# A change to a kernel

A Trainium2 kernel in raw Bass for eight cores. Each change is traced through the code before it is run; then its result is given, and at the end why.

## The inputs

From the reference program:

~~~python
kernel_name = 'mk_recurrent_d1_jaxref_1024_73f9ab'
def setup_inputs(seed: int = 0):
    np.random.seed(seed)
    _w = jnp.asarray
    def _L0_attn_setup():
        import jax, jax.numpy as jnp
        import numpy as np
        BS, L, D, N = (4, 2048, 1024, 16)
        key = jax.random.key(seed)
        ks = jax.random.split(key, 8)
        s = 1.0 / np.sqrt(D)
        x = jax.random.normal(ks[0], (BS, L, D), dtype=jnp.float32)
        W1 = jax.random.uniform(ks[1], (D, D), jnp.float32, -s, s)
        b1 = jax.random.uniform(ks[2], (D,), jnp.float32, -s, s)
        W2 = jax.random.uniform(ks[3], (D, N), jnp.float32, -s, s)
        b2 = jax.random.uniform(ks[4], (N,), jnp.float32, -s, s)
        W3 = jax.random.uniform(ks[5], (D, N), jnp.float32, -s, s)
        b3 = jax.random.uniform(ks[6], (N,), jnp.float32, -s, s)
        A = jax.random.normal(ks[7], (D, N), jnp.float32) * np.sqrt(2.0 / (D + N))
        return {'x': x, 'W1': W1, 'b1': b1, 'W2': W2, 'b2': b2, 'W3': W3, 'b3': b3, 'A': A}
    _L0_attn_in = _L0_attn_setup()
    def _L0_ffn_setup():
        import jax, jax.numpy as jnp
        import numpy as np
        IN_FEATURES = 1024
        ACT_BITS = 4
        def _hadamard(size: int) -> np.ndarray:
            h = np.array([[1.0]], dtype=np.float64)
            while h.shape[0] < size:
                h = np.block([[h, h], [h, -h]])
            return (h / np.sqrt(size)).astype(np.float32)
        def _quantize_activations(x, bits=ACT_BITS):
            pos = 2 ** (bits - 1) - 1
            neg = 2 ** (bits - 1)
            scale = jnp.clip(jnp.max(jnp.abs(jax.lax.stop_gradient(x)), axis=-1, keepdims=True), 1e-05) / pos
            q = jnp.clip(jnp.round(x / scale), -neg, pos) * scale
            return x + jax.lax.stop_gradient(q - x)
        def _ternary_quantize_ste(w):
            scale = jnp.clip(jnp.mean(jnp.abs(jax.lax.stop_gradient(w)), axis=1, keepdims=True), 1e-05)
            n = w / scale
            tern = jnp.where(n > 0.5, 1.0, jnp.where(n < -0.5, -1.0, 0.0))
            q = tern * scale
            return w + jax.lax.stop_gradient(q - w)
        key = jax.random.key(seed)
        k1, k2 = jax.random.split(key)
        x = jax.random.normal(k1, (8, 8192, IN_FEATURES), dtype=jnp.float32)
        bound = 1.0 / np.sqrt(IN_FEATURES)
        weight = jax.random.uniform(k2, (1024, IN_FEATURES), dtype=jnp.float32, minval=-bound, maxval=bound)
        return {'x': x, 'weight': weight}
    _L0_ffn_in = _L0_ffn_setup()
    _d = {
        "L0_attn_x": _L0_attn_in["x"],
        "L0_attn_W1": _L0_attn_in["W1"],
        "L0_attn_b1": _L0_attn_in["b1"],
        "L0_attn_W2": _L0_attn_in["W2"],
        "L0_attn_b2": _L0_attn_in["b2"],
        "L0_attn_W3": _L0_attn_in["W3"],
        "L0_attn_b3": _L0_attn_in["b3"],
        "L0_attn_A": _L0_attn_in["A"],
        "L0_ffn_weight": _L0_ffn_in["weight"],
    }
    _x0 = _d["L0_attn_x"]
    _d["L0_attn_x"] = jax.random.normal(jax.random.fold_in(jax.random.key(seed), 1), (2, 16384, 1024), dtype=_x0.dtype)
    del _x0
    return _d
~~~

## The kernel

This version passes the check below.

~~~python
import numpy as np
import ml_dtypes
from contextlib import ExitStack
import concourse.bass as bass
import concourse.mybir as mybir
from concourse.bass_utils import run_bass_kernel_spmd
F32 = mybir.dt.float32
BF16 = mybir.dt.bfloat16
F16 = mybir.dt.float16
AF = mybir.ActivationFunctionType
ALU = mybir.AluOpType
AX = mybir.AxisListType
NCORES = 8
DM = 1024
TPC = 32768 // NCORES
NT = TPC // 128
KC = 8
F = 2
LAG = 1
C0 = LAG
NX = 12
XL = NX - LAG - 2
NXN = F + 3
NXT = F + 2
NQT = F + LAG + 1
NQD = 4
NP = 4
NS = 8
LT = NT - 1
D_TAIL = NT - 2
TX = 4
TQ = 2
XS = (2, 3)
def _hadamard256_packed():
    h = np.array([[1.0]], dtype=np.float64)
    while h.shape[0] < 256:
        h = np.block([[h, h], [h, -h]])
    h = (h / 32.0).astype(np.float32)
    packed = h.reshape(2, 128, 256).transpose(1, 0, 2).reshape(128, 512)
    return np.ascontiguousarray(np.concatenate([packed, np.eye(128)], axis=1)).astype(np.float16)
def build_nc(nt=NT):
    nc = bass.Bass("TRN2", target_bir_lowering=False)
    x_hbm = nc.dram_tensor("x", [nt * 128, DM], F32, kind="ExternalInput").ap()
    w1_hbm = nc.dram_tensor("w1", [DM, DM], F32, kind="ExternalInput").ap()
    w23_hbm = nc.dram_tensor("w23", [128, KC * 32], F32, kind="ExternalInput").ap()
    b1_hbm = nc.dram_tensor("b1r", [1, DM], F32, kind="ExternalInput").ap()
    b23_hbm = nc.dram_tensor("b23r", [1, 32], F32, kind="ExternalInput").ap()
    wf_hbm = nc.dram_tensor("wf", [DM, DM], F32, kind="ExternalInput").ap()
    h_hbm = nc.dram_tensor("hpk", [128, 640], F16, kind="ExternalInput").ap()
    out_hbm = nc.dram_tensor("out", [nt * 128, DM], F32, kind="ExternalOutput").ap()
    with ExitStack() as es:
        S = lambda n, sh, dt: es.enter_context(nc.sbuf_tensor(n, sh, dt))
        SEM = lambda n: es.enter_context(nc.semaphore(n))
        W1c = [S(f"W1c{i}", [128, DM], BF16) for i in range(KC)]
        ternT = S("ternT", [128, KC * DM], BF16)
        Hs = S("Hs", [128, 640], F16)
        W23s = S("W23s", [128, KC * 32], BF16)
        b1f = S("b1f", [1, DM], F32)
        b23f = S("b23f", [1, 32], F32)
        ones = S("ones", [1, 128], BF16)
        w1r = S("w1r", [128, DM], BF16)
        c160 = S("c160", [128, 1], F32)
        ceps = S("ceps", [128, 1], F32)
        tgt = [S(f"tgt{i}", [128, DM], BF16) for i in range(2)]
        tlt = [S(f"tlt{i}", [128, DM], BF16) for i in range(2)]
        absum = S("absum", [128, KC], F32)
        sw = S("sw", [128, KC], F32)
        nsw = S("nsw", [128, KC], F32)
        swh = S("swh", [128, KC], F32)
        nswh = S("nswh", [128, KC], F32)
        wfx = [S(f"wfx{i}", [128, DM], F32) for i in range(2)]
        xb = [S(f"xb{i}", [128, DM], F32) for i in range(NX)]
        st6 = [S(f"st6_{i}", [128, 12], F32) for i in range(2)]
        mv = [S(f"mv{i}", [128, 2], F32) for i in range(4)]
        lnv = [S(f"lnv{i}", [128, 1], F32) for i in range(2)]
        rs = [S(f"rs{i}", [128, 1], F32) for i in range(4)]
        nm = [S(f"nm{i}", [128, 1], F32) for i in range(4)]
        xn = [S(f"xn{i}", [128, DM], F16) for i in range(NXN)]
        xnT = [S(f"xnT{i}", [128, DM], F16) for i in range(NXT)]
        uv = S("uv", [128, DM], F16)
        wq = [S(f"wq{i}", [128, DM], F16) for i in range(2)]
        mx = S("mx", [128, 1], F32)
        nsa = [S(f"nsa{i}", [128, 1], F32) for i in range(NS)]
        ninv = [S(f"ninv{i}", [128, 1], F32) for i in range(2)]
        cw = S("cw", [128, 16], F32)
        bc = S("bc", [128, 16], F32)
        dot = [S(f"dot{i}", [128, 1], F32) for i in range(2)]
        ncc = [S(f"ncc{i}", [128, 1], F32) for i in range(NS)]
        xqm = [S(f"xqm{i}", [128, DM], BF16) for i in range(2)]
        xqb = [S(f"xqb{i}", [128, DM], BF16) for i in range(2)]
        xqT = [S(f"xqT{i}", [128, DM], BF16) for i in range(NQT)]
        ez = S("ez", [128, DM], F32)
        delta = [S(f"delta{i}", [128, DM], F16) for i in range(2)]
        qd = [S(f"qd{i}", [128, DM], F16) for i in range(NQD)]
        eo = S("eo", [128, DM], F32)
        lo = S("lo", [128, DM], F32)
        sg = [S(f"sg{i}", [128, DM], F16) for i in range(2)]
        p = [S(f"p{i}", [128, DM], F32) for i in range(NP)]
        wfst = [p[0], p[1], p[2], p[3], eo, lo, wfx[0], wfx[1]]
        psZ = es.enter_context(nc.psum_tensor("psZ", [128, DM], F32))
        psH = es.enter_context(nc.psum_tensor("psH", [128, DM], F32))
        psO = [es.enter_context(nc.psum_tensor(f"psO{i}", [128, DM], F32)) for i in range(2)]
        sHS = SEM("sHS"); sW23 = SEM("sW23"); sB1 = SEM("sB1"); sB23 = SEM("sB23")
        sW1 = [SEM(f"sW1_{i}") for i in range(KC)]
        sWF = [SEM(f"sWF_{i}") for i in range(KC)]
        sX = [SEM(f"sX_{i}") for i in range(NX)]
        sXS = {t: SEM(f"sXS_{t}") for t in XS}
        sXNT = [SEM(f"sXNT_{i}") for i in range(NXT)]
        sXQT = [SEM(f"sXQT_{i}") for i in range(NQT)]
        sST = [SEM(f"sST_{i}") for i in range(NP)]
        sSE = [SEM(f"sSE_{i}") for i in range(3)]
        pZ = SEM("pZ"); pO = SEM("pO"); pB = SEM("pB"); pH = SEM("pH"); pT = SEM("pT"); pX = SEM("pX"); pQ = SEM("pQ")
        pR23 = SEM("pR23"); pR1 = SEM("pR1")
        aXN = SEM("aXN"); aLV = SEM("aLV"); aRS = SEM("aRS"); aEZ = SEM("aEZ"); aLZ = SEM("aLZ"); aR1 = SEM("aR1")
        aRD = SEM("aRD"); aEO = SEM("aEO"); aLO = SEM("aLO"); aSG = SEM("aSG"); aAB = SEM("aAB"); aTE = SEM("aTE"); aXT = SEM("aXT"); aQT = SEM("aQT")
        vK = SEM("vK"); vONE = SEM("vONE"); vSR1 = SEM("vSR1"); vSR23 = SEM("vSR23"); vON = SEM("vON"); vCW = SEM("vCW"); vDOT = SEM("vDOT"); vU = SEM("vU"); vW = SEM("vW"); vP = SEM("vP")
        vQ = SEM("vQ"); vQS = SEM("vQS"); vMX = SEM("vMX"); vNS = SEM("vNS"); vNI = SEM("vNI"); vNC = SEM("vNC")
        vST = SEM("vST"); vMV = SEM("vMV"); vNM = SEM("vNM"); vSH = SEM("vSH"); vD = SEM("vD")
        vSW = SEM("vSW"); vTG = SEM("vTG")
        gD = SEM("gD"); gB1 = SEM("gB1"); gB23 = SEM("gB23")
        W23s3 = W23s[:].rearrange("p (c n) -> p c n", c=KC)
        ternT3 = ternT[:].rearrange("p (c n) -> p c n", c=KC)
        T3 = lambda b: b[:].rearrange("p (c n) -> p c n", c=KC)
        def wait_x(eng, t):
            if t in XS:
                eng.wait_ge(sXS[t], 16)
            else:
                eng.wait_ge(sX[t % NX], 16 * len([u for u in range(t % NX, t + 1, NX) if u not in XS]))
        def wait_xnt(eng, t):
            if t < TX:
                eng.wait_ge(aXT, t + 1)
            else:
                eng.wait_ge(sXNT[t % NXT], 16 * len([u for u in range(TX, t + 1) if u % NXT == t % NXT]))
        def wait_xqt(eng, t):
            if t < TQ:
                eng.wait_ge(aQT, t + 1)
            else:
                eng.wait_ge(sXQT[t % NQT], 16 * len([u for u in range(TQ, t + 1) if u % NQT == t % NQT]))
        block = es.enter_context(nc.Block())
        @block.sync
        def _(sp):
            def load(t):
                if t >= NX:
                    if t - NX < D_TAIL:
                        sp.wait_ge(gD, t - NX + 1)
                sp.dma_start(out=xb[t % NX][:], in_=x_hbm[t * 128:(t + 1) * 128, :]).then_inc(sX[t % NX], 16)
            load(0)
            sp.dma_start(out=Hs[:], in_=h_hbm[:]).then_inc(sHS, 16)
            load(1)
            sp.dma_start(out=b23f[:], in_=b23_hbm[:]).then_inc(sB23, 16)
            sp.dma_start(out=b1f[:], in_=b1_hbm[:]).then_inc(sB1, 16)
            for t in range(4, C0 + XL):
                sp.wait_ge(sWF[min(KC - 1, t + 1)], 16)
                load(t)
            for c in range(C0, nt):
                t = c + F + 1
                if TX <= t < nt:
                    sp.wait_ge(aXN, t + 1)
                    if t >= NXT:
                        sp.wait_ge(pZ, t - NXT + 1)
                    sp.dma_start(out=T3(xnT[t % NXT]), in_=T3(xn[t % NXN]),
                                 transpose=True).then_inc(sXNT[t % NXT], 16)
                t = c + F - 1
                if TQ <= t < nt:
                    sp.wait_ge(vSH, t + 1)
                    if t >= NQT:
                        sp.wait_ge(pO, 2 * (t - NQT) + 2)
                    sp.dma_start(out=T3(xqT[t % NQT]), in_=T3(xqb[t % 2]),
                                 transpose=True).then_inc(sXQT[t % NQT], 16)
                if c + XL < nt:
                    load(c + XL)
            sp.wait_ge(vD, 1)
            sp.dma_start(out=out_hbm[D_TAIL * 128:(D_TAIL + 1) * 128, :], in_=p[D_TAIL % NP][:]).then_inc(sSE[0], 16)
            for h in range(2):
                sp.wait_ge(vD, LT - D_TAIL + h + 1)
                sp.dma_start(out=out_hbm[LT * 128:(LT + 1) * 128, h * 512:(h + 1) * 512],
                             in_=p[LT % NP][:, h * 512:(h + 1) * 512]).then_inc(sSE[1 + h], 16)
            for s in sSE:
                sp.wait_ge(s, 16)
        @block.tensor
        def _(pe):
            def z1_first():
                wait_xnt(pe, 0)
                pe.wait_ge(vDOT, 1)
                for ic in range(KC):
                    if ic == 0:
                        pe.wait_ge(gB1, 1)
                    else:
                        pe.wait_ge(vSR1, ic + 1)
                    for h in range(2):
                        last = pe.matmul(psZ[:, h * 512:(h + 1) * 512], xnT[0][:, ic * 128:(ic + 1) * 128],
                                         W1c[ic][:, h * 512:(h + 1) * 512], start=(ic == 0), stop=(ic == KC - 1))
                last.then_inc(pZ, 1)
            def z1(t, h):
                if h == 0:
                    wait_xnt(pe, t)
                else:
                    pe.wait_ge(vDOT, t + 1)
                for ic in range(KC):
                    last = pe.matmul(psZ[:, h * 512:(h + 1) * 512], xnT[t % NXT][:, ic * 128:(ic + 1) * 128],
                                     W1c[ic][:, h * 512:(h + 1) * 512], start=(ic == 0), stop=(ic == KC - 1))
                if h == 1:
                    last.then_inc(pZ, 1)
            def o3(t, h):
                o = psO[t % 2]
                if h == 0:
                    if t == 0:
                        pe.wait_ge(aTE, KC)
                    wait_xqt(pe, t)
                    if t >= 2:
                        pe.wait_ge(vP, t - 1)
                for ic in range(KC):
                    last = pe.matmul(o[:, h * 512:(h + 1) * 512], xqT[t % NQT][:, ic * 128:(ic + 1) * 128],
                                     ternT[:, ic * DM + h * 512:ic * DM + (h + 1) * 512],
                                     start=(ic == 0), stop=(ic == KC - 1))
                last.then_inc(pO, 1)
            def bcm(t):
                wait_xnt(pe, t)
                pe.wait_ge(vON, t + 1)
                if t == 0:
                    pe.wait_ge(gB23, 1)
                    pe.wait_ge(aR1, 1)
                else:
                    pe.wait_ge(aEZ, t)
                for ic in range(KC):
                    last = pe.matmul(psZ[:, 512:544], xnT[t % NXT][:, ic * 128:(ic + 1) * 128],
                                     W23s[:, ic * 32:(ic + 1) * 32], start=(ic == 0), stop=(ic == KC - 1))
                last.then_inc(pB, 1)
            def xh(t):
                pe.wait_ge(vW, t + 1)
                if t >= 1:
                    pe.wait_ge(aRD, t)
                else:
                    pe.wait_ge(vSR23, 1)
                for a in range(4):
                    for k in range(2):
                        last = pe.matmul(psH[:, a * 256:(a + 1) * 256],
                                         wq[t % 2][:, (2 * a + k) * 128:(2 * a + k + 1) * 128],
                                         Hs[:, k * 256:(k + 1) * 256], start=(k == 0), stop=(k == 1))
                last.then_inc(pH, 1)
            def turn(oc, b):
                pe.wait_ge(vTG, 2 * oc + 2)
                for ic in range(KC):
                    sl = slice(ic * 128, (ic + 1) * 128)
                    pe.matmul(psO[b][:, sl], tgt[oc % 2][:, sl], Hs[:, 512:640], start=True, stop=False)
                    last = pe.matmul(psO[b][:, sl], tlt[oc % 2][:, sl], Hs[:, 512:640], start=False, stop=True)
                last.then_inc(pT, 1)
            def turn_x(t, b):
                pe.wait_ge(aXN, t + 1)
                for ic in range(KC):
                    sl = slice(ic * 128, (ic + 1) * 128)
                    last = pe.matmul(psO[b][:, sl], xn[t % NXN][:, sl], Hs[:, 512:640], start=True, stop=True)
                last.then_inc(pX, 1)
            def turn_q(t, b):
                pe.wait_ge(vSH, t + 1)
                for ic in range(KC):
                    sl = slice(ic * 128, (ic + 1) * 128)
                    last = pe.matmul(psO[b][:, sl], xqb[t % 2][:, sl], Hs[:, 512:640], start=True, stop=True)
                last.then_inc(pQ, 1)
            def spread_w23():
                pe.wait_ge(vONE, 1)
                pe.wait_ge(sW23, 16)
                pe.matmul(psH[:, 0:32], ones[:], W23s[0:1, 0:32], start=True, stop=True).then_inc(pR23, 1)
            def spread_w1():
                pe.wait_ge(sW1[0], 16)
                for h in range(2):
                    last = pe.matmul(psZ[:, h * 512:(h + 1) * 512], ones[:], W1c[0][0:1, h * 512:(h + 1) * 512],
                                     start=True, stop=True)
                last.then_inc(pR1, 1)
            spread_w23()
            pe.wait_ge(sHS, 16)
            turn_x(0, 0)
            spread_w1()
            xh(0)
            bcm(0)
            turn_x(1, 1)
            pe.wait_ge(aXT, 1)
            turn(0, 0)
            pe.wait_ge(aXT, 2)
            turn_x(2, 1)
            pe.wait_ge(aTE, 1)
            turn(1, 0)
            xh(1)
            pe.wait_ge(aXT, 3)
            turn(2, 1)
            pe.wait_ge(aTE, 2)
            turn(3, 0)
            pe.wait_ge(aTE, 3)
            turn_q(0, 1)
            pe.wait_ge(aTE, 4)
            turn_q(1, 0)
            z1_first()
            pe.wait_ge(aQT, 1)
            turn(4, 1)
            pe.wait_ge(aQT, 2)
            turn_x(3, 0)
            bcm(1)
            pe.wait_ge(aTE, 5)
            turn(5, 1)
            pe.wait_ge(aXT, 4)
            turn(6, 0)
            pe.wait_ge(aTE, 6)
            turn(7, 1)
            z1(1, 0)
            xh(2)
            z1(1, 1)
            for c in range(C0, nt + LAG):
                if C0 < c < nt:
                    z1(c, 0)
                    z1(c, 1)
                if 0 <= c - LAG < nt:
                    o3(c - LAG, 0)
                if c + 1 < nt:
                    bcm(c + 1)
                if 0 <= c - LAG < nt:
                    o3(c - LAG, 1)
                if c + F < nt:
                    xh(c + F)
        @block.scalar
        def _(ac):
            ac.preload_act_table_set("natural_log_exp_and_others")
            def rstd(t):
                if t == 0:
                    ac.wait_ge(vK, 2)
                ac.wait_ge(vMV, t + 1)
                ac.activation(lnv[t % 2][:], mv[t % 4][:, 1:2], AF.Ln, bias=ceps[:]).then_inc(aLV, 1)
                ac.wait_ge(aLV, t + 1)
                ac.activation(rs[t % 4][:], lnv[t % 2][:], AF.Exp, scale=-0.5).then_inc(aRS, 1)
            def normal(t):
                ac.wait_ge(vNM, t + 1)
                if t >= NXN:
                    ac.wait_ge(vQ, t - NXN + 1)
                ac.activation(xn[t % NXN][:], xb[t % NX][:], AF.Identity,
                              bias=nm[t % 4][:], scale=rs[t % 4][:]).then_inc(aXN, 1)
            def evac_x(t, b):
                ac.wait_ge(pX, t + 1)
                ac.activation(xnT[t % NXT][:], psO[b][:], AF.Copy).then_inc(aXT, 1)
            def evac_q(t, b):
                ac.wait_ge(pQ, t + 1)
                ac.activation(xqT[t % NQT][:], psO[b][:], AF.Copy).then_inc(aQT, 1)
            def evac_w1r():
                ac.wait_ge(pR1, 1)
                ac.activation(w1r[:], psZ[:], AF.Copy).then_inc(aR1, 1)
            def round_q(t):
                ac.wait_ge(vNI, t + 1)
                if t >= 2:
                    ac.wait_ge(vSH, t - 1)
                ac.activation(xqm[t % 2][:], psH[:], AF.Identity, scale=ninv[t % 2][:],
                              bias=c160[:]).then_inc(aRD, 1)
            def exp_z(t):
                ac.wait_ge(pZ, t + 1)
                ac.activation(ez[:], psZ[:], AF.Exp).then_inc(aEZ, 1)
            def softplus(t):
                ac.wait_ge(aEZ, t + 1)
                if t >= 2:
                    ac.wait_ge(vQ, t - 1)
                ac.activation(delta[t % 2][:], ez[:], AF.Ln, bias=1.0).then_inc(aLZ, 1)
            def gate(t):
                ac.wait_ge(pO, 2 * t + 2)
                ac.activation(eo[:], psO[t % 2][:], AF.Exp, scale=nsa[t % NS][:]).then_inc(aEO, 1)
                ac.wait_ge(aEO, t + 1)
                ac.activation(lo[:], eo[:], AF.Ln, bias=1.0).then_inc(aLO, 1)
                ac.wait_ge(aLO, t + 1)
                if t >= 2:
                    ac.wait_ge(vQS, t - 1)
                ac.activation(sg[t % 2][:], lo[:], AF.Exp, scale=-1.0).then_inc(aSG, 1)
            def gate_half(t, h):
                sl = slice(h * 512, (h + 1) * 512)
                ac.wait_ge(pO, 2 * t + h + 1)
                ac.activation(eo[:, sl], psO[t % 2][:, sl], AF.Exp, scale=nsa[t % NS][:]).then_inc(aEO, 1)
                ac.wait_ge(aEO, t + h + 1)
                ac.activation(lo[:, sl], eo[:, sl], AF.Ln, bias=1.0).then_inc(aLO, 1)
                ac.wait_ge(aLO, t + h + 1)
                if h == 0:
                    ac.wait_ge(vQS, t - 1)
                ac.activation(sg[t % 2][:, sl], lo[:, sl], AF.Exp, scale=-1.0).then_inc(aSG, 1)
            def rowabs(oc):
                ac.wait_ge(sWF[oc], 16)
                if oc >= 2:
                    ac.wait_ge(aAB, oc - 1)
                ac.activation(sg[oc % 2][:], wfst[oc][:], AF.Abs, accum_out=absum[:, oc:oc + 1]).then_inc(aAB, 1)
            def evac_t(oc, b):
                ac.wait_ge(pT, oc + 1)
                ac.activation(ternT3[:, :, oc * 128:(oc + 1) * 128], T3(psO[b]),
                              AF.Copy).then_inc(aTE, 1)
            rstd(0)
            normal(0)
            rowabs(0)
            evac_x(0, 0)
            rstd(1)
            evac_w1r()
            rowabs(1)
            rstd(2)
            normal(1)
            rowabs(2)
            normal(2)
            rowabs(3)
            evac_x(1, 1)
            round_q(0)
            rowabs(4)
            evac_t(0, 0)
            evac_x(2, 1)
            evac_t(1, 0)
            evac_t(2, 1)
            round_q(1)
            evac_t(3, 0)
            evac_q(0, 1)
            rowabs(5)
            evac_q(1, 0)
            rowabs(6)
            rstd(3)
            rowabs(7)
            normal(3)
            exp_z(0)
            evac_t(4, 1)
            evac_x(3, 0)
            softplus(0)
            evac_t(5, 1)
            rstd(4)
            evac_t(6, 0)
            evac_t(7, 1)
            for c in range(C0, nt + LAG):
                if c + F - 1 < nt:
                    round_q(c + F - 1)
                if c < nt:
                    exp_z(c)
                if c + F + 1 < nt:
                    normal(c + F + 1)
                if c < nt:
                    softplus(c)
                if c + F + 2 < nt:
                    rstd(c + F + 2)
                if c - LAG == LT:
                    gate_half(LT, 0)
                    gate_half(LT, 1)
                else:
                    gate(c - LAG)
        @block.vector
        def _(dv):
            dv.memset(c160[:], 160.0).then_inc(vK, 1)
            dv.memset(ceps[:], 1e-5).then_inc(vK, 1)
            dv.memset(ones[:], 1.0).then_inc(vONE, 1)
            def stats(t):
                wait_x(dv, t)
                for half in range(2):
                    dv.bn_stats(st6[t % 2][:, 6 * half:6 * half + 6],
                                xb[t % NX][:, 512 * half:512 * half + 512]).then_inc(vST, 1)
            def aggr(t):
                dv.wait_ge(vST, 2 * t + 2)
                dv.bn_aggr(mv[t % 4][:], st6[t % 2][:]).then_inc(vMV, 1)
            def negmean(t):
                dv.wait_ge(aRS, t + 1)
                dv.tensor_scalar(nm[t % 4][:], mv[t % 4][:, 0:1], rs[t % 4][:], -1.0,
                                 ALU.mult, ALU.mult).then_inc(vNM, 1)
            def butterfly(t):
                xT = xnT[t % NXT]
                wait_xnt(dv, t)
                dv.tensor_tensor(uv[:, 0:512], xT[:, 0:512], xT[:, 512:DM], ALU.add).then_inc(vU, 1)
                dv.tensor_tensor(uv[:, 512:DM], xT[:, 0:512], xT[:, 512:DM], ALU.subtract).then_inc(vU, 1)
                u3 = uv[:].rearrange("p (a b n) -> p a b n", a=2, b=2)
                w3 = wq[t % 2][:].rearrange("p (a b n) -> p a b n", a=2, b=2)
                dv.wait_ge(vU, 2 * t + 2)
                if t >= 2:
                    dv.wait_ge(pH, t - 1)
                dv.tensor_tensor(w3[:, :, 0, :], u3[:, :, 0, :], u3[:, :, 1, :], ALU.add)
                dv.tensor_tensor(w3[:, :, 1, :], u3[:, :, 0, :], u3[:, :, 1, :], ALU.subtract).then_inc(vW, 1)
                dv.memset(xnT[t % NXT][0:1, 0:128], 1.0).then_inc(vON, 1)
            def absmax(t):
                dv.wait_ge(pH, t + 1)
                dv.tensor_reduce(mx[:], psH[:], AX.X, ALU.max, apply_absolute_value=True).then_inc(vMX, 1)
                dv.wait_ge(vMX, t + 1)
                dv.tensor_scalar(nsa[t % NS][:], mx[:], 1e-5, -1.0 / 7.0, ALU.max, ALU.mult).then_inc(vNS, 1)
                dv.wait_ge(vNS, t + 1)
                dv.reciprocal(ninv[t % 2][:], nsa[t % NS][:]).then_inc(vNI, 1)
            def shift(t):
                dv.wait_ge(aRD, t + 1)
                if TQ <= t - 2:
                    wait_xqt(dv, t - 2)
                elif t >= 2:
                    dv.wait_ge(pQ, t - 1)
                dv.tensor_scalar(xqb[t % 2][:], xqm[t % 2][:], -160.0, -1.0, ALU.add, ALU.mult).then_inc(vSH, 1)
            def bcdot(t):
                dv.wait_ge(pB, t + 1)
                dv.tensor_copy(cw[:], psZ[:, 528:544]).then_inc(vCW, 1)
                dv.wait_ge(vCW, t + 1)
                dv.scalar_tensor_tensor(bc[:], psZ[:, 512:528], 1.0, cw[:], ALU.mult, ALU.mult,
                                        accum_out=dot[t % 2][:]).then_inc(vDOT, 1)
            def negscale(t):
                dv.wait_ge(vDOT, t + 1)
                dv.tensor_scalar(ncc[t % NS][:], dot[t % 2][:], nsa[t % NS][:], None,
                                 ALU.mult).then_inc(vNC, 1)
            def times_delta(t):
                dv.wait_ge(aLZ, t + 1)
                dv.tensor_tensor(qd[t % NQD][:], xn[t % NXN][:], delta[t % 2][:], ALU.mult).then_inc(vQ, 1)
            def times_gate(t):
                dv.wait_ge(aSG, t + 1)
                dv.wait_ge(vQ, t + 1)
                dv.tensor_tensor(qd[t % NQD][:], qd[t % NQD][:], sg[t % 2][:], ALU.mult).then_inc(vQS, 1)
            def product(t):
                dv.wait_ge(vQS, t + 1)
                dv.wait_ge(vNC, t + 1)
                if t >= NP:
                    dv.wait_ge(sST[t % NP], 16 * (t // NP))
                dv.scalar_tensor_tensor(p[t % NP][:], psO[t % 2][:], ncc[t % NS][:], qd[t % NQD][:],
                                        ALU.mult, ALU.mult).then_inc(vP, 1)
                if t >= D_TAIL:
                    dv.wait_ge(vP, t + 1)
                    dv.tensor_tensor(p[t % NP][:], xb[t % NX][:], p[t % NP][:], ALU.subtract).then_inc(vD, 1)
            def end_half(t, h):
                sl = slice(h * 512, (h + 1) * 512)
                dv.wait_ge(aSG, t + h + 1)
                dv.tensor_tensor(qd[t % NQD][:, sl], qd[t % NQD][:, sl], sg[t % 2][:, sl], ALU.mult).then_inc(vQS, 1)
                dv.wait_ge(vQS, t + h + 1)
                if h == 0:
                    dv.wait_ge(sST[t % NP], 16 * (t // NP))
                dv.scalar_tensor_tensor(p[t % NP][:, sl], psO[t % 2][:, sl], ncc[t % NS][:], qd[t % NQD][:, sl],
                                        ALU.mult, ALU.mult).then_inc(vP, 1)
                dv.wait_ge(vP, t + h + 1)
                dv.tensor_tensor(p[t % NP][:, sl], xb[t % NX][:, sl], p[t % NP][:, sl], ALU.subtract).then_inc(vD, 1)
            def less_row0(ic):
                if ic == 0:
                    dv.wait_ge(aR1, 1)
                dv.wait_ge(sW1[ic], 16)
                dv.tensor_tensor(W1c[ic][:], W1c[ic][:], w1r[:], ALU.subtract).then_inc(vSR1, 1)
            def less_row0_23():
                dv.wait_ge(pR23, 1)
                dv.tensor_tensor(W23s3, W23s3, psH[:, 0:32].unsqueeze(1).broadcast_to([128, KC, 32]),
                                 ALU.subtract).then_inc(vSR23, 1)
            def scales(a, b):
                dv.wait_ge(aAB, b)
                dv.tensor_scalar(swh[:, a:b], absum[:, a:b], 0.5 / DM, 0.5e-5, ALU.mult, ALU.max)
                dv.tensor_scalar(sw[:, a:b], absum[:, a:b], 1.0 / DM, 1e-5, ALU.mult, ALU.max)
                dv.tensor_scalar(nswh[:, a:b], absum[:, a:b], -0.5 / DM, -0.5e-5, ALU.mult, ALU.min)
                dv.tensor_scalar(nsw[:, a:b], absum[:, a:b], -1.0 / DM, -1e-5, ALU.mult, ALU.min).then_inc(vSW, 1)
                dv.wait_ge(vSW, b // 2)
            def prep(oc):
                w = wfst[oc]
                if oc >= 2:
                    dv.wait_ge(pT, oc - 1)
                dv.tensor_scalar(tgt[oc % 2][:], w[:], swh[:, oc:oc + 1], sw[:, oc:oc + 1],
                                 ALU.is_gt, ALU.mult).then_inc(vTG, 1)
                dv.tensor_scalar(tlt[oc % 2][:], w[:], nswh[:, oc:oc + 1], nsw[:, oc:oc + 1],
                                 ALU.is_lt, ALU.mult).then_inc(vTG, 1)
            stats(0)
            aggr(0)
            less_row0_23()
            negmean(0)
            stats(1)
            aggr(1)
            stats(2)
            butterfly(0)
            less_row0(0)
            aggr(2)
            scales(0, 2)
            negmean(1)
            prep(0)
            negmean(2)
            prep(1)
            absmax(0)
            scales(2, 4)
            less_row0(1)
            prep(2)
            less_row0(2)
            butterfly(1)
            less_row0(3)
            prep(3)
            absmax(1)
            less_row0(4)
            shift(0)
            less_row0(5)
            shift(1)
            less_row0(6)
            bcdot(0)
            less_row0(7)
            negscale(0)
            stats(3)
            scales(4, 6)
            aggr(3)
            prep(4)
            negmean(3)
            prep(5)
            scales(6, 8)
            stats(4)
            prep(6)
            aggr(4)
            bcdot(1)
            prep(7)
            stats(5)
            negmean(4)
            aggr(5)
            butterfly(2)
            for c in range(C0, nt + LAG + 1):
                if C0 < c < nt:
                    bcdot(c)
                if c + F - 1 < nt:
                    absmax(c + F - 1)
                if c + F < nt:
                    butterfly(c + F)
                if 0 <= c - 1 < nt:
                    times_delta(c - 1)
                if 0 <= c - 1 - LAG < LT:
                    times_gate(c - 1 - LAG)
                if c + F - 1 < nt:
                    shift(c + F - 1)
                if 0 <= c - 1 - LAG < LT:
                    product(c - 1 - LAG)
                if c - 1 - LAG == LT:
                    end_half(LT, 0)
                    end_half(LT, 1)
                if c + F + 3 < nt:
                    stats(c + F + 3)
                if c < nt:
                    negscale(c)
                if c + F + 3 < nt:
                    aggr(c + F + 3)
                if c + F + 2 < nt:
                    negmean(c + F + 2)
        @block.gpsimd
        def _(g):
            def load_w1(ic):
                g.dma_start(out=W1c[ic][:], in_=w1_hbm[ic * 128:(ic + 1) * 128, :]).then_inc(sW1[ic], 16)
            def load_wf(oc):
                g.dma_start(out=wfst[oc][:], in_=wf_hbm[oc * 128:(oc + 1) * 128, :]).then_inc(sWF[oc], 16)
            g.dma_start(out=W23s[:], in_=w23_hbm[:]).then_inc(sW23, 16)
            load_wf(0)
            g.dma_start(out=xb[2][:], in_=x_hbm[2 * 128:3 * 128, :]).then_inc(sXS[2], 16)
            load_w1(0)
            load_wf(1)
            g.dma_start(out=xb[3][:], in_=x_hbm[3 * 128:4 * 128, :]).then_inc(sXS[3], 16)
            load_wf(2)
            load_wf(3)
            load_wf(4)
            for ic in range(1, KC):
                load_w1(ic)
            for oc in range(5, KC):
                load_wf(oc)
            g.wait_ge(vSR23, 1)
            g.wait_ge(sB23, 16)
            g.tensor_copy(W23s[0:1, 0:32], b23f[:]).then_inc(gB23, 1)
            g.wait_ge(vSR1, 1)
            g.wait_ge(sB1, 16)
            g.tensor_copy(W1c[0][0:1, :], b1f[:]).then_inc(gB1, 1)
            for t in range(D_TAIL):
                g.wait_ge(vP, t + 1)
                g.tensor_tensor(p[t % NP][:], xb[t % NX][:], p[t % NP][:], ALU.subtract).then_inc(gD, 1)
                g.wait_ge(gD, t + 1)
                g.dma_start(out=out_hbm[t * 128:(t + 1) * 128, :], in_=p[t % NP][:]).then_inc(sST[t % NP], 16)
            for s in range(NP):
                g.wait_ge(sST[s], 16 * len(range(s, D_TAIL, NP)))
    return nc
_CACHE = {}
def kernel(L0_attn_x, L0_attn_W1, L0_attn_b1, L0_attn_W2, L0_attn_b2,
           L0_attn_W3, L0_attn_b3, L0_attn_A, L0_ffn_weight):
    del L0_attn_A
    x = np.ascontiguousarray(np.asarray(L0_attn_x, dtype=np.float32).reshape(32768, DM))
    W1 = np.ascontiguousarray(np.asarray(L0_attn_W1, dtype=np.float32))
    W23 = np.concatenate([np.asarray(L0_attn_W2, dtype=np.float32), np.asarray(L0_attn_W3, dtype=np.float32)], axis=1)
    W23 = np.ascontiguousarray(W23.reshape(KC, 128, 32).transpose(1, 0, 2).reshape(128, KC * 32))
    b1r = np.ascontiguousarray(np.asarray(L0_attn_b1, dtype=np.float32).reshape(1, DM))
    b23r = np.ascontiguousarray(np.concatenate(
        [np.asarray(L0_attn_b2, dtype=np.float32), np.asarray(L0_attn_b3, dtype=np.float32)]).reshape(1, 32))
    wf = np.ascontiguousarray(np.asarray(L0_ffn_weight, dtype=np.float32))
    if "nc" not in _CACHE:
        _CACHE["nc"] = build_nc()
        _CACHE["hpk"] = _hadamard256_packed()
    nc = _CACHE["nc"]
    common = dict(w1=W1, w23=W23, b1r=b1r, b23r=b23r, wf=wf, hpk=_CACHE["hpk"])
    in_maps = [dict(common, x=np.ascontiguousarray(x[i * TPC:(i + 1) * TPC])) for i in range(NCORES)]
    res = run_bass_kernel_spmd(nc, in_maps, core_ids=list(range(NCORES)))
    out = np.concatenate([np.asarray(r["out"]) for r in res.results], axis=0)
    return out.reshape(2, 16384, DM)
~~~

## The check

Each version is built for the chip and then run in the instruction-level simulator with its race detector on. The run must end, and the outputs must be finite and agree with the reference within bounds. A version can fail by a data race, a semaphore race, a deadlock, NaN or inf, wrong values, a read of memory that it has not written, or a refusal by the build. The simulator fills memory that was never written with NaN and refuses most reads of bytes that still belong to an earlier tile.

## Change 1, to the kernel above

~~~diff
--- before.py
+++ after.py
@@ -145,8 +145,8 @@
                         sp.wait_ge(gD, t - NX + 1)
                 sp.dma_start(out=xb[t % NX][:], in_=x_hbm[t * 128:(t + 1) * 128, :]).then_inc(sX[t % NX], 16)
             load(0)
+            load(1)
             sp.dma_start(out=Hs[:], in_=h_hbm[:]).then_inc(sHS, 16)
-            load(1)
             sp.dma_start(out=b23f[:], in_=b23_hbm[:]).then_inc(sB23, 16)
             sp.dma_start(out=b1f[:], in_=b1_hbm[:]).then_inc(sB1, 16)
             for t in range(4, C0 + XL):
@@ -219,7 +219,6 @@
                 pe.wait_ge(vON, t + 1)
                 if t == 0:
                     pe.wait_ge(gB23, 1)
-                    pe.wait_ge(aR1, 1)
                 else:
                     pe.wait_ge(aEZ, t)
                 for ic in range(KC):
@@ -230,8 +229,6 @@
                 pe.wait_ge(vW, t + 1)
                 if t >= 1:
                     pe.wait_ge(aRD, t)
-                else:
-                    pe.wait_ge(vSR23, 1)
                 for a in range(4):
                     for k in range(2):
                         last = pe.matmul(psH[:, a * 256:(a + 1) * 256],
@@ -258,64 +255,68 @@
                     last = pe.matmul(psO[b][:, sl], xqb[t % 2][:, sl], Hs[:, 512:640], start=True, stop=True)
                 last.then_inc(pQ, 1)
             def spread_w23():
+                pe.wait_ge(sW23, 16)
+                pe.wait_ge(aR1, 1)
+                pe.matmul(psZ[:, 0:32], ones[:], W23s[0:1, 0:32], start=True, stop=True).then_inc(pR23, 1)
+            def spread_w1():
                 pe.wait_ge(vONE, 1)
-                pe.wait_ge(sW23, 16)
-                pe.matmul(psH[:, 0:32], ones[:], W23s[0:1, 0:32], start=True, stop=True).then_inc(pR23, 1)
-            def spread_w1():
                 pe.wait_ge(sW1[0], 16)
                 for h in range(2):
                     last = pe.matmul(psZ[:, h * 512:(h + 1) * 512], ones[:], W1c[0][0:1, h * 512:(h + 1) * 512],
                                      start=True, stop=True)
                 last.then_inc(pR1, 1)
-            spread_w23()
             pe.wait_ge(sHS, 16)
             turn_x(0, 0)
             spread_w1()
+            spread_w23()
             xh(0)
+            turn_x(1, 1)
             bcm(0)
-            turn_x(1, 1)
             pe.wait_ge(aXT, 1)
-            turn(0, 0)
+            turn_x(2, 0)
             pe.wait_ge(aXT, 2)
-            turn_x(2, 1)
+            turn(0, 1)
             pe.wait_ge(aTE, 1)
-            turn(1, 0)
+            turn(1, 1)
             xh(1)
             pe.wait_ge(aXT, 3)
-            turn(2, 1)
+            turn(2, 0)
             pe.wait_ge(aTE, 2)
-            turn(3, 0)
+            turn(3, 1)
             pe.wait_ge(aTE, 3)
-            turn_q(0, 1)
+            turn_q(0, 0)
+            z1_first()
             pe.wait_ge(aTE, 4)
-            turn_q(1, 0)
-            z1_first()
+            turn_q(1, 1)
             pe.wait_ge(aQT, 1)
-            turn(4, 1)
+            turn(4, 0)
+            xh(2)
             pe.wait_ge(aQT, 2)
-            turn_x(3, 0)
+            turn(5, 1)
             bcm(1)
             pe.wait_ge(aTE, 5)
-            turn(5, 1)
-            pe.wait_ge(aXT, 4)
             turn(6, 0)
             pe.wait_ge(aTE, 6)
             turn(7, 1)
+            pe.wait_ge(aTE, 7)
+            turn_x(3, 0)
             z1(1, 0)
-            xh(2)
             z1(1, 1)
             for c in range(C0, nt + LAG):
-                if C0 < c < nt:
+                if C0 < c < LT - 1:
                     z1(c, 0)
                     z1(c, 1)
-                if 0 <= c - LAG < nt:
-                    o3(c - LAG, 0)
-                if c + 1 < nt:
+                o3(c - LAG, 0)
+                if c + 1 < LT:
                     bcm(c + 1)
-                if 0 <= c - LAG < nt:
-                    o3(c - LAG, 1)
+                elif c == LT:
+                    bcm(LT)
+                o3(c - LAG, 1)
                 if c + F < nt:
                     xh(c + F)
+                if LT - 1 <= c < nt:
+                    z1(c, 0)
+                    z1(c, 1)
         @block.scalar
         def _(ac):
             ac.preload_act_table_set("natural_log_exp_and_others")
@@ -384,44 +385,46 @@
                 ac.activation(ternT3[:, :, oc * 128:(oc + 1) * 128], T3(psO[b]),
                               AF.Copy).then_inc(aTE, 1)
             rstd(0)
+            rowabs(0)
             normal(0)
-            rowabs(0)
+            rstd(1)
+            rstd(2)
             evac_x(0, 0)
-            rstd(1)
             evac_w1r()
             rowabs(1)
-            rstd(2)
             normal(1)
+            normal(2)
             rowabs(2)
-            normal(2)
+            evac_x(1, 1)
             rowabs(3)
-            evac_x(1, 1)
             round_q(0)
+            evac_t(0, 1)
             rowabs(4)
-            evac_t(0, 0)
-            evac_x(2, 1)
-            evac_t(1, 0)
-            evac_t(2, 1)
+            evac_x(2, 0)
+            evac_t(1, 1)
+            evac_t(2, 0)
+            evac_t(3, 1)
+            evac_q(0, 0)
+            rowabs(5)
             round_q(1)
-            evac_t(3, 0)
-            evac_q(0, 1)
-            rowabs(5)
-            evac_q(1, 0)
             rowabs(6)
+            rowabs(7)
+            exp_z(0)
+            evac_q(1, 1)
+            softplus(0)
+            evac_t(4, 0)
             rstd(3)
-            rowabs(7)
+            evac_t(5, 1)
             normal(3)
-            exp_z(0)
-            evac_t(4, 1)
-            evac_x(3, 0)
-            softplus(0)
-            evac_t(5, 1)
-            rstd(4)
             evac_t(6, 0)
             evac_t(7, 1)
+            rstd(4)
+            evac_x(3, 0)
             for c in range(C0, nt + LAG):
                 if c + F - 1 < nt:
                     round_q(c + F - 1)
+                if LT - 1 <= c < nt:
+                    gate(c - LAG)
                 if c < nt:
                     exp_z(c)
                 if c + F + 1 < nt:
@@ -433,7 +436,7 @@
                 if c - LAG == LT:
                     gate_half(LT, 0)
                     gate_half(LT, 1)
-                else:
+                elif c < LT - 1:
                     gate(c - LAG)
         @block.vector
         def _(dv):
@@ -524,7 +527,7 @@
                 dv.tensor_tensor(W1c[ic][:], W1c[ic][:], w1r[:], ALU.subtract).then_inc(vSR1, 1)
             def less_row0_23():
                 dv.wait_ge(pR23, 1)
-                dv.tensor_tensor(W23s3, W23s3, psH[:, 0:32].unsqueeze(1).broadcast_to([128, KC, 32]),
+                dv.tensor_tensor(W23s3, W23s3, psZ[:, 0:32].unsqueeze(1).broadcast_to([128, KC, 32]),
                                  ALU.subtract).then_inc(vSR23, 1)
             def scales(a, b):
                 dv.wait_ge(aAB, b)
@@ -543,60 +546,60 @@
                                  ALU.is_lt, ALU.mult).then_inc(vTG, 1)
             stats(0)
             aggr(0)
-            less_row0_23()
             negmean(0)
             stats(1)
             aggr(1)
             stats(2)
+            aggr(2)
+            negmean(1)
+            negmean(2)
             butterfly(0)
+            less_row0_23()
+            scales(0, 2)
             less_row0(0)
-            aggr(2)
-            scales(0, 2)
-            negmean(1)
             prep(0)
-            negmean(2)
+            absmax(0)
             prep(1)
-            absmax(0)
+            bcdot(0)
+            less_row0(1)
+            butterfly(1)
+            less_row0(2)
             scales(2, 4)
-            less_row0(1)
+            less_row0(3)
             prep(2)
-            less_row0(2)
-            butterfly(1)
-            less_row0(3)
+            less_row0(4)
             prep(3)
+            less_row0(5)
+            shift(0)
+            less_row0(6)
+            negscale(0)
+            less_row0(7)
             absmax(1)
-            less_row0(4)
-            shift(0)
-            less_row0(5)
+            butterfly(2)
+            scales(4, 6)
             shift(1)
-            less_row0(6)
-            bcdot(0)
-            less_row0(7)
-            negscale(0)
+            prep(4)
             stats(3)
-            scales(4, 6)
+            scales(6, 8)
+            prep(5)
             aggr(3)
-            prep(4)
+            prep(6)
             negmean(3)
-            prep(5)
-            scales(6, 8)
+            prep(7)
+            bcdot(1)
             stats(4)
-            prep(6)
             aggr(4)
-            bcdot(1)
-            prep(7)
             stats(5)
+            aggr(5)
             negmean(4)
-            aggr(5)
-            butterfly(2)
             for c in range(C0, nt + LAG + 1):
-                if C0 < c < nt:
+                if C0 < c < LT:
                     bcdot(c)
                 if c + F - 1 < nt:
                     absmax(c + F - 1)
                 if c + F < nt:
                     butterfly(c + F)
-                if 0 <= c - 1 < nt:
+                if 0 <= c - 1 < LT - 1:
                     times_delta(c - 1)
                 if 0 <= c - 1 - LAG < LT:
                     times_gate(c - 1 - LAG)
@@ -604,6 +607,10 @@
                     shift(c + F - 1)
                 if 0 <= c - 1 - LAG < LT:
                     product(c - 1 - LAG)
+                if c == LT:
+                    bcdot(c)
+                if LT - 1 <= c - 1 < nt:
+                    times_delta(c - 1)
                 if c - 1 - LAG == LT:
                     end_half(LT, 0)
                     end_half(LT, 1)
@@ -621,19 +628,22 @@
                 g.dma_start(out=W1c[ic][:], in_=w1_hbm[ic * 128:(ic + 1) * 128, :]).then_inc(sW1[ic], 16)
             def load_wf(oc):
                 g.dma_start(out=wfst[oc][:], in_=wf_hbm[oc * 128:(oc + 1) * 128, :]).then_inc(sWF[oc], 16)
-            g.dma_start(out=W23s[:], in_=w23_hbm[:]).then_inc(sW23, 16)
+            def load_xs(t):
+                g.dma_start(out=xb[t][:], in_=x_hbm[t * 128:(t + 1) * 128, :]).then_inc(sXS[t], 16)
             load_wf(0)
-            g.dma_start(out=xb[2][:], in_=x_hbm[2 * 128:3 * 128, :]).then_inc(sXS[2], 16)
+            load_xs(2)
             load_w1(0)
             load_wf(1)
-            g.dma_start(out=xb[3][:], in_=x_hbm[3 * 128:4 * 128, :]).then_inc(sXS[3], 16)
+            g.dma_start(out=W23s[:], in_=w23_hbm[:]).then_inc(sW23, 16)
+            load_xs(3)
             load_wf(2)
             load_wf(3)
             load_wf(4)
             for ic in range(1, KC):
                 load_w1(ic)
-            for oc in range(5, KC):
-                load_wf(oc)
+            load_wf(5)
+            load_wf(6)
+            load_wf(7)
             g.wait_ge(vSR23, 1)
             g.wait_ge(sB23, 16)
             g.tensor_copy(W23s[0:1, 0:32], b23f[:]).then_inc(gB23, 1)
~~~

### Trace

1. The diff, in order.
 - sync: `load(1)` moves ahead of the Hs load; sems `sX[1]`, `sHS`.
 - `bcm`: drops `pe.wait_ge(aR1, 1)` at t = 0. `xh`: drops `pe.wait_ge(vSR23, 1)`.
 - `spread_w23`: target psH[:, 0:32] becomes psZ[:, 0:32]; it waits `aR1`; the `vONE` wait moves to `spread_w1`.
 - PE prologue: new order and new psO banks for `turn`, `turn_x`, `turn_q`; `pe.wait_ge(aXT, 4)` goes, `pe.wait_ge(aTE, 7)` comes.
 - PE loop: `z1(30)`, `z1(31)` and `bcm(31)` move.
 - ACT prologue: new order, matching banks; `gate(29)`, `gate(30)` move ahead of `exp_z`.
 - DVE: `less_row0_23` reads psZ; new prologue order; `bcdot(31)`, `times_delta(30)` and `times_delta(31)` move.
 - gpsimd: W23s load moves later; `load_xs` helper with the same sXS sems.

2. Loads. Each DMA keeps its own semaphore and wait: `wait_x(dv, 1)` on sX[1], `pe.wait_ge(sHS, 16)`, `pe.wait_ge(sW23, 16)`. `load_xs(2)` and `load_xs(3)` write the same tiles as before. Closed.

3. `spread_w23` in psZ. `spread_w1` writes both psZ banks; ACT `evac_w1r` reads them and increments aR1; `spread_w23` waits `aR1` 1 and overwrites columns 0..31. DVE `less_row0_23` waits pR23 and reads them (one PSUM operand, the other in SBUF). May `bcm(0)` or `z1_first` overwrite too soon? `bcm(0)` writes columns 512..543, the other bank, and stands behind the aR1 wait in PE order. `z1_first` follows `bcm(0)`, which waited gB23, and gpsimd raises gB23 only after `g.wait_ge(vSR23, 1)`. `ones` is covered by vONE in `spread_w1`, ahead of `spread_w23`. psH has no earlier user than `xh(0)`, so the dropped vSR23 wait is not needed. Closed.

4. Deadlock in the prologue, first part. DVE reaches `negmean(2)` on aRS 3, supplied by `rstd(0..2)`; these need vMV 1..3. ACT `normal(0)` gives aXN 1, PE `turn_x(0, 0)` pX 1, `evac_x(0, 0)` aXT 1, `evac_w1r` aR1. `butterfly(0)` gives vW 1, `xh(0)` pH 1. `less_row0_23` gives vSR23, then gB23, then `bcm(0)` pB 1. `scales(0, 2)` needs aAB 2 from `rowabs(1)`, issued before `normal(1)`. `bcdot(0)` gets pB 1 and gives vDOT 1. No cycle so far.

5. Second part. `turn(0, 1)` needs vTG 2, `turn(1, 1)` vTG 4: `prep(0)`, `prep(1)` precede `bcdot(0)`. `xh(1)` needs vW 2 from `butterfly(1)` and aRD 1. `prep(2)` needs pT 1, `prep(3)` pT 2. `z1_first` needs vSR1 8; `less_row0(7)` needs no later PE work. `absmax(1)` gets pH 2; `round_q(1)` follows; `shift(1)` gives vSH 2 to `turn_q(1, 1)`. `prep(4)` needs pT 3, `prep(5)` pT 4, `prep(6)` pT 5, `prep(7)` pT 6, each issued earlier on PE. `rstd(3)` needs vMV 4 from `aggr(3)`, after `prep(5)`; `normal(3)` needs `negmean(3)`; `bcdot(1)` needs pB 2 from `bcm(1)`, which waits aEZ 1. `rstd(4)` needs `aggr(4)`, after `bcdot(1)`. The prologue drains.

6. psO banks, write after read, in PE order.
 - psO[0]: `turn_x(0)`; `turn_x(2)` behind aXT 1; `turn(2)` behind aXT 3; `turn_q(0)` behind aTE 3; `turn(4)` behind aQT 1; `turn(6)` behind aTE 5; `turn_x(3)` behind aTE 7.
 - psO[1]: `turn_x(1)`; `turn(0)` behind aXT 2; `turn(1)` aTE 1; `turn(3)` aTE 2; `turn_q(1)` aTE 4; `turn(5)` aQT 2; `turn(7)` aTE 6.
 All prologue handovers hold. What hands psO[0] from `turn_x(3, 0)` to the loop remains open.

7. The first loop writer of psO[0] is `o3(0, 0)` at c = 1: `o = psO[t % 2]`. Its waits at t = 0 are `pe.wait_ge(aTE, KC)` and `wait_xqt(pe, 0)`, which is `aQT` 1; the vP wait is skipped. The reader to finish is `evac_x(3, 0)`, `ac.activation(xnT[t % NXT][:], psO[b][:], AF.Copy).then_inc(aXT, 1)`, the fourth aXT increment. On ACT it stands after `evac_t(7, 1)` (the eighth aTE) and after `rstd(4)`. So aTE 8 says nothing about it.

8. Does another wait order it? Between `turn_x(3, 0)` and `o3(0, 0)` PE runs `z1(1, 0)`, waiting aXT 2, and `z1(1, 1)`, waiting vDOT 2. vDOT 2 comes from `bcdot(1)`, which waits pB 2 and its own vCW 2; on DVE it precedes `stats(4)`, so no aXT 4 lies behind it. The first aXT 4 wait on any engine is in `butterfly(3)`, in DVE's loop at c = 1; PE sees that only through vW 4 in `xh(3)`, after `o3(0, 0)` and `o3(0, 1)`. At c = 1, `C0 < c` is false, so no further z1 intervenes. Previously `pe.wait_ge(aXT, 4)` stood ahead of `turn(6, 0)`; that wait is removed and aTE 7 guards a different handover. Hence PE writes psO[0] with nothing ordering ACT's read of the same two banks.

9. Consequence. `start=True` in o3 overwrites the transposed xn(3) that ACT copies into xnT[3]. ACT may be held in `rstd(4)`, which needs `stats(4)`, `aggr(4)` on DVE, while PE has only the 16 z1(1) matmuls between. The Trainium skill's PSUM page says a TensorE write and a ScalarE access on the same bank and quadrant must be separated by a semaphore; the hardware does not arbitrate.

10. The tail. nt = 32, LT = 31. PE c = 29 runs `bcm(30)`; c = 30 runs `o3(29)`, then `z1(30)` with vDOT 31; c = 31 runs `o3(30, 0)`, `bcm(31)` on aEZ 31, `o3(30, 1)`, `z1(31)`. ACT c = 30: `gate(29)` on pO 60, `exp_z(30)`; c = 31: `gate(30)` on pO 62, `exp_z(31)`. DVE c = 31: `product(29)`, `bcdot(31)`, `times_delta(30)`; c = 32: `times_gate(30)`, `product(30)`, `times_delta(31)`. aEO, vQS and vDOT counts keep their order, every tile is handled once, and no cycle appears. `softplus(31)` waits vQ 30, from `times_delta(29)` at c = 30. Closed.

11. Weighing. Loads, psZ reuse, prologue progress and tail hold. One fault stands: `o3(0, 0)` against `evac_x(3, 0)` on psO[0], unordered because the aXT 4 wait was lost. Whether the two overlap in time depends on the schedule, but the missing order is in the code on every schedule, and a race detector should meet it. The forecast is a data race; wrong values from xnT[3] would be the later symptom.

Verdict before the run: it fails with a data race (chance of passing: 6 in 100).

### Result

The version failed with a data race.

~~~text
PsumBankConflict: PSUM bank conflict (core 0): Activation READ(psO0) and the earlier PE WRITE(psO0) both use PSUM bank 4, partitions 0-31, and nothing orders them: the earlier instruction is PE instruction #257 and engine Activation is only synchronized with PE instructions through #235.
Prior Instruction I-600 :  PE Matmult out=[dt.float32@psO0_set:[[1024, 128], [1, 512]]] in=[dt.bfloat16@ternT_set+5120:[[8192, 128], [1, 512]], dt.bfloat16@xqT0_set+640:[[1024, 128], [1, 128]]] start_tensor_calc=False stop_tensor_calc=False tile_size=(128, 128) tile_position=(0, 0) 
Current Instruction I-2419 : ACT Activation out=[dt.float16@xnT3_set:[[1024, 128], [1, 1024]]] in=[dt.float32@psO0_set:[[1024, 128], [1, 1024]], 0, 1, 0] func=ActivationFunctionType.Copy  update:S[aXT]++1
~~~

## Trying a fix

Steps 7 and 8 found it: I-600, ternT offset 5120 with xqT0 offset 640, is the ic = 5 matmul of o3(0, 0); I-2419 is evac_x(3, 0). PE needs aXT 4 first. Same slip in the tail: end_half reads qd[3] after times_delta(31) without a vQ wait, since product(30) now precedes it.

~~~diff
--- before.py
+++ after.py
@@ -303,4 +303,5 @@
             z1(1, 0)
             z1(1, 1)
+            pe.wait_ge(aXT, 4)
             for c in range(C0, nt + LAG):
                 if C0 < c < LT - 1:
@@ -513,4 +514,5 @@
                 sl = slice(h * 512, (h + 1) * 512)
                 dv.wait_ge(aSG, t + h + 1)
+                dv.wait_ge(vQ, t + 1)
                 dv.tensor_tensor(qd[t % NQD][:, sl], qd[t % NQD][:, sl], sg[t % 2][:, sl], ALU.mult).then_inc(vQS, 1)
                 dv.wait_ge(vQS, t + h + 1)
~~~

aXT reaches 4 only when evac_x(3, 0) has read psO[0], so o3(0, 0) follows it. No cycle arises: rstd(4) needs aggr(4), behind bcdot(1), whose bcm(1) PE issued earlier. vQ reaches 32 at times_delta(31), queued on DVE before end_half, so that wait ends too. The remaining risk is another same-engine dependence opened by the reordered prologue or tail. Chance of passing: 88 in 100.

The patched version passed the check.

The run confirms that both waits can be met and that no race is reported on `psO[0]`; it is the simulator's, not a chip's. It never tested the vQ wait alone, so that hunk's need rests on the code. The patch cures the fault and gives up no part of the change. At h = 1 the vQ wait repeats what h = 0 waited for. `evac_x(3, 0)` moved ahead of `evac_t(7, 1)` would bring it under aTE 8 instead.

## Why change 1 failed

The rule, from the message and the Trainium skill's PSUM page, is that two engines on one bank and quadrant need a semaphore between them. Before the change `turn(6, 0)`, behind aXT 4, was the last prologue user of `psO[0]`, so aTE 8 covered it. On a chip the two could collide, or copy overwritten data into xnT3; no chip run is shown.

The second rule is the Trainium skill's, from its Vector engine page: program order on one engine does not make a read after a write safe.

The trace in hindsight. The forecast was right, by the right cause; steps 7 and 8 decided it.

Step 8 is false in "the same two banks": only bank 4 is open. Between the halves, `bcm(2)` waits aEZ 2, raised by `exp_z(1)` behind `evac_x(3, 0)` on ACT's FIFO. So PE is ordered behind that copy before vW 4, which step 8 missed.

Step 10's "Closed" and step 11's "tail hold" and "One fault stands" are false: the tail lacked the vQ 32 wait. Earlier, `times_gate(30)` came after `times_delta(31)` and `product(30)` waited its vQS 31, which covered `end_half(31, 0)`. The patched version's `dv.wait_ge(vQ, t + 1)` supplies the count. The check stopped at the first fault, so no run shown here reports this one.

The message calls PE's write the earlier access, which fits step 9's "may be held"; it does not show that the two overlapped in time, which step 11 left open.

To carry over. When a prologue is reordered over shared PSUM, take the last evacuation of each bank and check that the main loop's first writer is ordered after it, by that evacuation's own count or by one that a compute instruction or a drain raises behind it. A count that the same engine raised earlier does not do.
